# A change to a kernel

A Trainium2 kernel in raw Bass. Each change is traced through the code before it is run; then its result is given, and at the end why.

## The inputs

From the reference program:

~~~python
kernel_name = 'mk_gnn_ffn_d1_gnn_r8_1947c7'
~~~

The reference program's inputs, by name, type and shape:

~~~text
x: float32 [2500, 512]
src: int32 [40000]
dst: int32 [40000]
L0_gnn_W_e: float32 [8, 512, 64]
L0_gnn_W_r: float32 [8, 512, 64]
L0_gnn_a: float32 [8, 320]
L0_ffn_Wg: float32 [512, 8]
L0_ffn_W1: float32 [8, 512, 256]
L0_ffn_b1: float32 [8, 256]
L0_ffn_W2: float32 [8, 256, 512]
L0_ffn_b2: float32 [8, 512]
~~~

## The kernel

This version passes the check below. Parts that the changes do not touch are left out, as marked.

~~~python
from contextlib import ExitStack
import concourse.bass as bass
from concourse import mybir
F32 = mybir.dt.float32
BF16 = mybir.dt.bfloat16
I32 = mybir.dt.int32
U32 = mybir.dt.uint32
ALU = mybir.AluOpType
ACT = mybir.ActivationFunctionType
AX_X = mybir.AxisListType.X
P = 128
N = 2500
F = 512
NB = -(-N // P)
TAIL = N - (NB - 1) * P
HEADS = 8
D = F // HEADS
CH = F // P
# ... lines 19 to 22 left out
GT = 4
# ... lines 24 to 28 left out
LC = GT * P
TW = F + HEADS
# ... lines 31 to 36 left out
EXPERTS = 8
HID = 256
HCH = HID // P
NT = (2 * N + EXPERTS * (P - 1)) // P
STAT_ENDS = (8, 15, NB)
STAT_PARTS = (slice(0, 4), slice(4, 12), slice(12, NB))
RING, FLAT, LRING, SOON = 5, 3, 4, 1
# ... lines 44 to 46 left out
AHEAD = 6
HOME = GT * TW + F
WIDE_AT = (GT - 1) * TW
ROWS_ROOM = 2 * CH * LC * 2 + (RING - FLAT) * HOME
SLOTS = 2
HW = D + 1
# ... lines 53 to 62 left out
    def sb(self, name, shape, dt=F32):
        return self.ctx.enter_context(self.nc.sbuf_tensor(name, shape, dt))
# ... lines 65 to 84 left out
def project_and_sort(nc, k, sem, x, src, dst, we, wr, a, table_d, both_d, he_d, local_d):
    x_sb, hrs = k["x_sb"], k["hrs"]
    XB, SB, XT, AR = 6, 6, 4, 4
    with ExitStack() as ctx:
        s = Space(nc, ctx)
        part_of = lambda n: k["rows"][:, n * CH * F:(n + 1) * CH * F]
        w_e = part_of(0).rearrange("p (c f) -> p c f", c=CH)
        w_r = part_of(1).rearrange("p (c f) -> p c f", c=CH)
        a_all = s.sb("a_all", [P, HEADS, 4 * D])
        prod = part_of(2).rearrange("p (c h d) -> p c h d", c=CH, h=HEADS)
        lin = s.sb("lin", [P, CH, 2 * HEADS])
        dif = s.sb("dif", [P, CH, HEADS])
# ... lines 97 to 102 left out
        xt = part_of(3).rearrange("p (r c n) -> p r c n", r=XT, c=CH)
        row = k["rows"][:, 4 * CH * F:4 * CH * F + XB * TW].rearrange("p (r w) -> p r w", r=XB)
        xn = k["rows"][:, 4 * CH * F + XB * TW:4 * CH * F + XB * TW + 2 * F].rearrange("p (r f) -> p r f", r=2)
        he = s.sb("he", [P, 2, F])
        sq = s.sb("sq", [P, SB, HEADS, D])
        own = s.sb("own", [P, 2, HEADS])
        lin_sb = s.sb("lin_sb", [P, XB, 2 * HEADS])
        lin_src = s.sb("lin_src", [P, NB, HEADS])
        lin_rest = s.sb("lin_rest", [P, NB, HEADS])
# ... lines 112 to 155 left out
        def on_sync(sp):
# ... lines 157 to 161 left out
            for c in range(CH):
                sp.dma_start(w_r[:, c, :].rearrange("p (h d) -> p h d", h=HEADS),
                             wr[:, c * P:(c + 1) * P, :].rearrange("h p d -> p h d")).then_inc(wrin, 16)
            for c in range(CH):
                sp.dma_start(w_e[:, c, :].rearrange("p (h d) -> p h d", h=HEADS),
# ... lines 167 to 245 left out
        def on_scalar(act):
# ... lines 247 to 265 left out
            def turned(b):
# ... lines 267 to 269 left out
                act.copy(xt[:, b % XT, :, :], t_ps[:, b % 2, :].rearrange("p (c n) -> p c n", c=CH)).then_inc(xt_ready, 1)
# ... lines 271 to 292 left out
            def keep_lin(b):
                act.wait_ge(lin_done, b + 1)
                act.copy(lin_sb[:, b % XB, :], l_ps[:, 0:2 * HEADS]).then_inc(lin_ready, 1)
# ... lines 296 to 324 left out
        def on_tensor(pe):
# ... lines 326 to 332 left out
            def project_r(b):
# ... lines 334 to 336 left out
                for c in range(CH):
                    if b == 0:
                        pe.wait_ge(wrin, 16 * CH)
                    done = pe.matmul(r_ps[:, b % 2, :], xt[:, b % XT, c, :], w_r[:, c, :], start=(c == 0), stop=(c == CH - 1))
# ... lines 341 to 343 left out
            def project_e(b):
# ... lines 345 to 348 left out
                for c in range(CH):
                    done = pe.matmul(e_ps[:, b % 2, :], xt[:, b % XT, c, :], w_e[:, c, :], start=(c == 0), stop=(c == CH - 1))
# ... lines 351 to 353 left out
            def project_lin(b):
# ... lines 355 to 357 left out
                for c in range(CH):
                    last = pe.matmul(l_ps[:, 0:2 * HEADS], xt[:, b % XT, c, :], lin[:, c, :], start=(c == 0), stop=(c == CH - 1))
# ... lines 360 to 402 left out
        def on_vector(dve):
# ... lines 404 to 422 left out
            def weigh():
# ... lines 424 to 426 left out
                w4e = w_e[:, :, :].rearrange("p c (h d) -> p c h d", h=HEADS)
                w4r = w_r[:, :, :].rearrange("p c (h d) -> p c h d", h=HEADS)
                for w, piece, out in ((w4r, 2, dif[:, :, :]), (w4e, 0, lin[:, :, 0:HEADS]), (w4e, 1, lin[:, :, HEADS:])):
                    link(dve.tensor_tensor(prod[:, :, :, :], w, bcast(a_all[:, :, piece * D:(piece + 1) * D], 1, CH), ALU.mult))
                    link(dve.tensor_reduce(out, prod[:, :, :, :], AX_X, ALU.add))
                mark(dve.tensor_tensor(lin[:, :, 0:HEADS], lin[:, :, 0:HEADS], dif[:, :, :], ALU.subtract))
                dve.tensor_tensor(lin[:, :, HEADS:], lin[:, :, HEADS:], dif[:, :, :], ALU.add).then_inc(linr, 1)
                link(dve.tensor_scalar(a_all[:, :, 3 * D:], a_all[:, :, 3 * D:], 0.5, None, ALU.mult))
            def finish(i):
# ... lines 436 to 442 left out
                mark(dve.tensor_tensor(lin_src[:, b:b + 2, :], terms[:, :, 0:HEADS], own[:, :, :], ALU.add))
                dve.tensor_tensor(row[:, b % XB:b % XB + 2, F:TW], terms[:, :, HEADS:], own[:, :, :], ALU.add).then_inc(row_ready, 1)
# ... lines 445 to 587 left out
def score_edges(nc, k, sem, a, table_d, both_d, local_d, he_d, early_d):
# ... lines 589 to 591 left out
    with ExitStack() as ctx:
        s = Space(nc, ctx)
        half = 2 * CH * LC
        ab, uv = (k["rows"][:, n * half:(n + 1) * half].rearrange("p (r c j) -> p r c j", r=2, c=CH) for n in range(2))
        gd_more = k["rows"][:, 2 * half:].rearrange("p (r w) -> p r w", w=HOME)
        home_of = lambda n: k["gd"][:, n % RING, :] if n % RING < FLAT else gd_more[:, n % RING - FLAT, :]
        rows_of = lambda n: home_of(n)[:, 0:GT * TW].rearrange("p (t w) -> p t w", w=TW)
        spread = k["spread"]
        hot = s.sb("hot_t", [P, 2, LC], BF16)
        home = k["x_sb"][:, :, :].rearrange("p b f -> p (b f)")[:, FLAT * HOME:]
        first = home[:, 0:LC]
        lin_sum = s.sb("lin_sum", [P, GT, HEADS])
# ... lines 604 to 625 left out
        early_out = [sem(f"early_out{j}") for j in range(RING)]
# ... lines 627 to 630 left out
        def on_sync(sp):
            def keep_early(n):
                tg, st = order[n]
                lo = (st * TG + tg) * P
                sp.wait_ge(got[n % RING], 16 * GT * (n // RING + 1))
                sp.dma_start(early_d[lo:lo + P, :], home_of(n)[:, GT * TW:]).then_inc(early_out[n % RING], 16)
# ... lines 637 to 646 left out
            for j in range(RING):
                sp.wait_ge(early_out[j], 16 * len(range(j, G, RING)))
# ... lines 649 to 651 left out
        def on_gpsimd(pool):
            for n in range(SOON, G):
                tg, st = order[n]
                r = n % RING
                if n >= RING:
                    pool.wait_ge(dturned, CH * (n - RING) + CH)
                    pool.wait_ge(extras, n - RING + 1)
                    pool.wait_ge(early_out[r], 16 * (n // RING))
# ... lines 660 to 664 left out
            for j in range(FLAT, RING):
                pool.wait_ge(early_out[j], 16 * len(range(j, G, RING)))
# ... lines 667 to 674 left out
        def on_vector(dve):
            link = k["dve_chain"].on(dve)
            mark = k["dve_chain"].mark
            def one_hot(n):
                dve.wait_ge(locs[n % LRING], 16 * (n // LRING + 1))
                dve.tensor_scalar(hot[:, n % 2, :], spread[:, n % LRING, :], k["line"][:, :], None, ALU.is_equal).then_inc(hots, 1)
            def subtract(n, t):
                if t == 0:
                    dve.wait_ge(got[n % RING], 16 * GT * (n // RING + 1))
# ... lines 684 to 689 left out
            def add_lin(n):
# ... lines 691 to 693 left out
                dve.tensor_reduce(lin_sum[:, :, :], lin_ps[:, n % 2, 0:GT * 3 * HEADS].rearrange("p (t i h) -> p t h i", t=GT, i=3),
# ... lines 695 to 715 left out
            def strip_scores(tg, step):
                lo, hi = tg * LC, (tg + 1) * LC
                if step == 0:
                    dve.wait_ge(kept, tg + 1)
                    link(dve.scalar_tensor_tensor(al[:, lo:hi], al[:, lo:hi], SLOPE, al[:, lo:hi], ALU.mult, ALU.max))
                if step == 1:
                    before = -BIG if tg == 0 else fw[:, lo - 1:lo]
                    link(dve.tensor_tensor_scan(fw[:, lo:hi], pen[:, lo:hi], al[:, lo:hi], before, ALU.add, ALU.max))
                if step == 2:
                    link(dve.tensor_tensor(first, al[:, lo:hi], lead[:, lo:hi], ALU.add))
                if step == 3:
# ... lines 727 to 730 left out
            for n in range(G + 2):
# ... lines 732 to 754 left out
                for step in range(4):
                    if n >= STRIPS + 4 + step and (n - 4 - step) % STRIPS == 0 and n - 4 - step < G:
                        strip_scores((n - 4 - step) // STRIPS - 1, step)
            for step in range(4):
                strip_scores(TG - 1, step)
# ... lines 760 to 783 left out
        def on_tensor(pe):
# ... lines 785 to 799 left out
            def fetch(n, t, blk):
# ... lines 801 to 803 left out
                h = hot[:, n % 2, t * P:(t + 1) * P]
# ... lines 805 to 809 left out
                pe.matmul(lin_ps[:, n % 2, t * 3 * HEADS:(t + 1) * 3 * HEADS], h,
# ... lines 811 to 832 left out
                for c in range(CH):
                    if n == G - 1 or c == 0:
                        pe.wait_ge(vr, CH * n + (c + 1 if n == G - 1 else CH))
                    last = pe.matmul(sc_ps[32 * c:32 * (c + 1), :], heads[:, column], uv[:, n % 2, c, :],
                                     start=(st == 0), stop=final, tile_position=(0, 32 * c), skip_group_check=True)
                last.then_inc(red, 1)
            for n in range(G + 2):
                if n < G:
                    blocks = blocks_of(n)
                if 0 <= n - PICK_AT <= TG:
                    pick(n - PICK_AT)
                for t in range(GT):
                    if n < G:
                        fetch(n, t, blocks[t])
                    if 1 <= n <= G:
                        turn(n - 1, t)
                    if t == 2 and n >= 2:
                        reduce(n - 2)
            pe.wait_ge(ask, 1)
            for c in range(4):
                last = pe.transpose(lin_row[0:1, c * P:(c + 1) * P], ends[:, c:c + 1], k["ident"][:, :])
            last.then_inc(rows_up, 1)
            pe.wait_ge(ask, 2)
            for c in range(2):
                last = pe.transpose(gs_ps[:, 0, c:c + 1], cin[:, c, :, :, :].rearrange("p c s h -> p (c s h)"), k["ident"][0:1, 0:1])
            last.then_inc(cols_down, 1)
            for n in range(TG):
                tg = TG - 1 - n
                pe.wait_ge(exped, n + 1)
                if n >= 2:
                    pe.wait_ge(att_kept, n - 1)
                for t in range(GT):
                    lo = tg * LC + t * P
                    last = pe.transpose(d_ps[:, n % 2, t * P:(t + 1) * P], al[:, lo:lo + P], k["ident"][:, :])
                last.then_inc(att_turned, 1)
        def on_scalar(act):
            act.wait_ge(k["extracted"], 3)
            def weigh(n, c):
                j = n % 2
                act.wait_ge(dturned, CH * n + c + 1)
                if n >= 2:
                    act.wait_ge(red, n - 1)
                act.activation(ab[:, j, c, :], d_ps[:, c % 2, :], ACT.Abs).then_inc(abr, 1)
                act.wait_ge(abr, CH * n + c + 1)
                act.activation(uv[:, j, c, :], ab[:, j, c, :], ACT.Identity, bias=raw[:, 0, c:c + 1],
                               scale=raw[:, 1, c:c + 1]).then_inc(ur, 1)
            def keep(tg):
                act.wait_ge(red, STRIPS * (tg + 1))
                act.copy(al[:, tg * LC:(tg + 1) * LC], sc_ps[:, :]).then_inc(kept, 1)
            for n in range(G + 1):
                if n < G:
                    for c in range(CH):
                        weigh(n, c)
                if n >= STRIPS and n % STRIPS == 0:
                    keep(n // STRIPS - 1)
            for n in range(TG):
                tg = TG - 1 - n
                act.wait_ge(shift_done, n + 1)
                act.activation(al[:, tg * LC:(tg + 1) * LC], al[:, tg * LC:(tg + 1) * LC], ACT.Exp).then_inc(exped, 1)
                if n >= 1:
                    act.wait_ge(att_turned, n)
                    act.copy(att[:, (tg + 1) * GT:(tg + 2) * GT, :, :, :].rearrange("p t c s h -> p (t c s h)"),
                             d_ps[:, (n - 1) % 2, :]).then_inc(att_kept, 1)
            act.wait_ge(att_turned, TG)
            act.copy(att[:, 0:GT, :, :, :].rearrange("p t c s h -> p (t c s h)"), d_ps[:, (TG - 1) % 2, :]).then_inc(att_kept, 1)
        return dict(sync=on_sync, gpsimd=on_gpsimd, scalar=on_scalar, tensor=on_tensor, vector=on_vector)
def sum_messages(nc, k, sem, x, he_d, early_d, wg, xn_d):
    RING, ROWS = 4, AHEAD
    GB = 4
    LAST = STAT_ENDS[-2]
    COPIED_BY_DVE = (NB - 3, NB - 1)
    by_dve = lambda b: sum(c <= b for c in COPIED_BY_DVE)
    x_sb, acc, att = k["x_sb"], k["acc"], k["att"]
    accs = acc.rearrange("p (b h w) -> p b h w", h=HEADS, w=HW)
    st = k["st"]
    with ExitStack() as ctx:
        s = Space(nc, ctx)
        g = k["msg_rows"].rearrange("p r (t c h d) -> p r t c h d", t=GT, c=CH, h=2)
        msg = s.sb("msg", [P, RING, GT * HEADS * HW])
        msgs = msg[:, :, :].rearrange("p r (t c h w) -> p r t c h w", t=GT, c=CH, h=2)
        halves = msg[:, :, :].rearrange("p r (t j w) -> p r t j w", t=GT, j=2)
        hot = s.sb("hot", [P, RING, GT, P])
        small = k["rows"][:, ROWS * GT * F:]
        rden = small[:, 0:NB * HEADS].rearrange("p (b h) -> p b h", h=HEADS)
        mv = s.sb("mv2", [P, NB, 2])
        move = s.sb("move2", [P, NB])
        var = s.sb("var2", [P, NB])
        root = s.sb("root2", [P, NB])
        rstd = s.sb("rstd2", [P, NB])
        not_before = s.sb("tiles_not_before", [P, Q])
        through = s.sb("tiles_through", [P, 1])
        through_i = s.sb("tiles_through_i", [1, P], I32)
        turn_i = s.sb("block_turn_i", [1, Q], I32)
        none = s.sb("no_sums", [P, 1])
        wg_sb = small[:, NB * HEADS:NB * HEADS + CH * 32].rearrange("p (c e) -> p c e", c=CH)
        sum_parts = small[:, NB * HEADS + CH * 32:NB * HEADS + CH * 32 + 32]
        lt = hot[:, 0:2, :, :].rearrange("p r t n -> p r (t n)")
        xn = k["rows"][:, 0:NB * F].rearrange("p (b f) -> p b f", f=F)
        xt = msg[:, 0:2, 0:CH * GB * P].rearrange("p r (c n) -> p r c n", c=CH)
        m_ps = s.ps("m_ps", [P, SLOTS, 2, F])
        t_ps = s.ps("t_ps2", [P, 2, F])
        g_ps = s.ps("g_ps", [P, NB, EXPERTS])
        l_ps = m_ps[:, 0, :, :]
        half_of = lambda ap: ap.rearrange("p (j h) w -> p j (h w)", j=2)
        hots, summed = sem("m_weights_then_hots"), sem("m_tiles_summed_and_one")
        made = sem("m_made")
        got = k["msg_rows_in"]
        xback, clear = sem("x_back"), sem("x_tail_clear")
        freed, evacuated, ends_counted, ends_turned, ends_ready = sem("slot_free"), sem("block_out"), sem("turns_then_ends_counted"), sem("ends_turned"), sem("ends_ready")
        rden_ready, scaled, xadd, stats = sem("rden_ready"), sem("acc_scaled"), sem("x_added"), sem("stats2")
        rready, rdone, normed, wgin, gate_made = sem("var_ready2"), sem("root_done2"), sem("norm_ready2"), sem("wg_in"), sem("gate_constants")
        xn_ready, xn_late, tp, xt_ready, gated = sem("xn_ready2"), sem("xn_late"), sem("x_turned2"), sem("xt_ready2"), sem("gated")
        scaled_act, xt_late = sem("acc_scaled_by_act"), sem("xt_ready_by_dve")
        SCALED_BY_ACT = (2, 4, 7, 9, 12, 14)
        logit, kept = sem("logit_parts_done"), sem("logit_parts_kept")
        first_tile = message_tile
        loaded = k["msg_row_loaded"]
        rows_landed = lambda n: 16 * (GT - 1) * (n // ROWS + 1)
        row_loaded = lambda n: 16 * (n // ROWS + 1)
        slot_of = lambda o: (o + 1) % SLOTS
        def wait_normal(eng, b):
            if b < LAST:
                eng.wait_ge(xn_ready, b + 1)
            else:
                eng.wait_ge(xn_late, b - LAST + 1)
        with nc.Block() as block:
            @block.sync
            def _(sp):
                for n in range(AHEAD, G):
                    r, lo = n % ROWS, first_tile(n) // GT * P
                    sp.wait_ge(made, GT * (n - ROWS + 1))
                    sp.dma_start(g[:, r, GT - 1, :, :, :].rearrange("p c h d -> p (c h d)"), early_d[lo:lo + P, :]).then_inc(loaded[r], 16)
                    b = n - 2 * AHEAD
                    if 0 <= b < NB:
                        if b == NB - 1:
                            sp.wait_ge(clear, 1)
                        rows = P if b < NB - 1 else TAIL
                        sp.dma_start(x_sb[0:rows, b, :], x[b * P:b * P + rows, :]).then_inc(xback, 16)
                    if b == NB:
                        sp.wait_ge(gate_made, 1)
                        sp.dma_start(wg_sb[:, :, 0:EXPERTS], wg.rearrange("(c p) e -> p c e", p=P)).then_inc(wgin, 16)
                for b in range(0, NB, 2):
                    wait_normal(sp, b + 1)
                    if b + 1 >= LAST > b:
                        wait_normal(sp, b)
                    sp.dma_start(xn_d[b * P:(b + 2) * P, :].rearrange("(b p) f -> p b f", p=P),
                                 xn[:, b:b + 2, :]).then_inc(k["xn_out"], 16)
                sp.wait_ge(k["xn_out"], 16 * (NB // 2))
            @block.gpsimd
            def _(pool):
                pool.memset(wg_sb[:, :, :], 0.0).then_inc(gate_made, 1)
                pool.memset(sum_parts[:, :], 0.0).then_inc(gate_made, 1)
                pool.wait_ge(gate_made, 2)
                for c in range(CH):
                    pool.affine_select(out=sum_parts[:, :], in_=sum_parts[:, :], compare_op=ALU.not_equal, fill=1.0,
                                       base=-32 * c, pattern=[[-1, 32]], channel_multiplier=1).then_inc(gate_made, 1)
                    pool.wait_ge(gate_made, c + 3)
                for n in range(AHEAD, G):
                    r, q = n % ROWS, first_tile(n)
                    pool.wait_ge(made, GT * (n - ROWS + 1))
                    for t in range(GT - 1):
                        pool.indirect_dma_start(g[:, r, t, :, :, :].rearrange("p c h d -> p (c h d)"), None, he_d,
                                                bass.IndirectOffsetOnAxis(ap=k["target"][:, q + t:q + t + 1], axis=0)).then_inc(got[r], 16)
                pool.wait_ge(rden_ready, 1)
                for b in range(NB):
                    if b in SCALED_BY_ACT:
                        continue
                    row = accs[:, b, :, 0:D]
                    pool.tensor_tensor(row, row, bcast(rden[:, b, :], 2, D), ALU.mult).then_inc(scaled, 1)
            @block.scalar
            def _(act):
                act.wait_ge(ends_ready, 1)
                for o in range(NB):
                    end = act.value_load(through_i[0:1, o:o + 1], min_val=1, max_val=Q + 1)
                    act.wait_ge(summed, end)
                    sums = m_ps[:, slot_of(o), :, 0:HEADS // 2 * HW]
                    act.copy(half_of(accs[:, NB - 1 - o, :, :]), sums).then_inc(evacuated, 1)
                    if o + SLOTS < NB:
                        act.wait_ge(evacuated, o + 1)
                        act.copy(sums, none[:, :].unsqueeze(2).to_broadcast([P, 2, HEADS // 2 * HW])).then_inc(freed, 1)
# ... lines 1013 to 1020 left out
                def turned(b):
                    act.wait_ge(tp, b + 1)
                    group, t = b // GB, b % GB
                    if group >= 2 and t == 0:
                        act.wait_ge(logit, group - 1)
                    act.copy(xt[:, group % 2, :, t * P:(t + 1) * P],
                             t_ps[:, b % 2, :].rearrange("p (c n) -> p c n", c=CH)).then_inc(xt_ready, 1)
                def keep(group):
# ... lines 1029 to 1031 left out
                    act.copy(lt[:, group % 2, :], l_ps[:, group % 2, :]).then_inc(kept, 1)
                act.wait_ge(rden_ready, 1)
                for b in SCALED_BY_ACT:
                    for h in range(HEADS):
# ... lines 1036 to 1039 left out
                for b in range(NB):
# ... lines 1041 to 1047 left out
                    if b % GB == 1 and b > GB:
                        keep(b // GB - 1)
                keep(NB // GB - 1)
            @block.vector
            def _(dve):
# ... lines 1053 to 1055 left out
                for slot in range(SLOTS):
                    dve.memset(m_ps[:, slot, :, 0:HEADS // 2 * HW], 0.0).then_inc(freed, 1)
# ... lines 1058 to 1062 left out
                def weigh(n, t):
                    r, tg, strip = n % RING, (G - 1 - n) % TG, (G - 1 - n) // TG
# ... lines 1065 to 1067 left out
                for n in range(G):
                    r, tg, strip = n % RING, (G - 1 - n) % TG, (G - 1 - n) // TG
                    if n >= RING:
                        dve.wait_ge(summed, GT * (n - RING + 1) + 1)
                    q = first_tile(n)
                    dve.tensor_tensor(hot[:, r, :, :], bcast(k["iota"][:, :], 1, GT), bcast(k["local"][:, q:q + GT], 2, P),
# ... lines 1074 to 1094 left out
                for b in range(NB + 1):
                    if b < NB:
# ... lines 1097 to 1100 left out
                        row = x_sb[:, b, :].rearrange("p (h d) -> p h d", h=HEADS)
# ... lines 1102 to 1120 left out
                for b in COPIED_BY_DVE:
                    dve.wait_ge(tp, b + 1)
                    dve.wait_ge(logit, b // GB - 1)
                    dve.tensor_copy(xt[:, b // GB % 2, :, b % GB * P:(b % GB + 1) * P],
                                    t_ps[:, b % 2, :].rearrange("p (c n) -> p c n", c=CH)).then_inc(xt_late, 1)
                dve.wait_ge(gated, NB // GB)
                dve.tensor_copy(k["logits"][:, :, :], g_ps[:, :, :])
            @block.tensor
            def _(pe):
# ... lines 1130 to 1132 left out
                for n in range(G):
                    r, q = n % RING, first_tile(n)
                    _, turn = nc.values_load_multi_w_load_instructions(
                        turn_i[0:1, q:q + GT], engines=[mybir.EngineType.PE], min_val=1, max_val=NB)
                    for t in range(GT - 1, -1, -1):
# ... lines 1138 to 1141 left out
                        for j in range(2):
                            last = pe.matmul(m_ps[:, bass.ds(turn[t] & (SLOTS - 1), 1), j, 0:HEADS // 2 * HW].rearrange("p a f -> p (a f)"),
                                             hot[:, r, t, :], halves[:, r, t, j, :], start=False, stop=True, skip_group_check=True)
# ... lines 1145 to 1149 left out
                def logits(group):
                    wait_turned((group + 1) * GB - 1)
                    if group >= 2:
                        pe.wait_ge(kept, group - 1)
                    for c in range(CH):
                        last = pe.matmul(l_ps[32 * c:32 * (c + 1), group % 2, :], wg_sb[:, c, :], xt[:, group % 2, c, :],
                                         start=True, stop=True, tile_position=(0, 32 * c), skip_group_check=True)
                    last.then_inc(logit, 1)
                def turn_back(group):
                    pe.wait_ge(kept, group + 1)
                    for t in range(GB):
                        last = pe.matmul(g_ps[:, group * GB + t, :], lt[:, group % 2, t * P:(t + 1) * P], sum_parts[:, 0:EXPERTS],
# ... lines 1162 to 1165 left out
                for b in range(NB):
# ... lines 1167 to 1172 left out
                    if b % GB == 0 and b >= GB:
                        logits(b // GB - 1)
                    if b % GB == GB - 1 and b >= GB:
                        turn_back(b // GB - 1)
                logits(NB // GB - 1)
                turn_back(NB // GB - 1)
def route(nc, k, sem, w1, b1, w2, b2):
    with ExitStack() as ctx:
        s = Space(nc, ctx)
        NT2 = NT + NT % 2
# ... lines 1183 to 1220 left out
        empty_i = s.sb("empty_i", [P, NT], I32)
        empty = s.sb("empty", [P, NT])
        taken = s.sb("taken", [P, 2, NT])
        whose = s.sb("whose", [P, NT])
        second = s.sb("second", [P, NT])
        ti = s.sb("tile_i", [P, NT2], I32)
        tf = s.sb("tile_f", [P, NT])
        tile_bf = s.sb("tile_bf", [P, NT2], BF16)
        cmp = s.sb("cmp2", [P, NT, EXPERTS - 1])
        te = s.sb("te", [P, NT])
# ... lines 1231 to 1238 left out
        with nc.Block() as block:
# ... lines 1240 to 1249 left out
            def _(pool):
                pool.iota(token_i[:, :], pattern=[[P, NB]], base=0, channel_multiplier=1).then_inc(ids, 1)
                pool.iota(order_i[:, :], pattern=[[1, 2 * NB]], base=1, channel_multiplier=0).then_inc(ids, 1)
                pool.iota(empty_i[:, :], pattern=[[1, NT]], base=(2 * NB + 1) * P, channel_multiplier=NT).then_inc(ids, 1)
# ... lines 1254 to 1258 left out
                pool.tensor_copy(tf[:, :], ti[:, 0:NT]).then_inc(ids, 1)
# ... lines 1260 to 1300 left out
            def _(dve):
# ... lines 1302 to 1310 left out
                link(dve.tensor_scalar(nowhere[:, :], valid[:, :], float(-NT * P), float(NT * P), ALU.mult, ALU.add))
# ... lines 1312 to 1314 left out
                link(dve.tensor_tensor(g[:, :, :], lg[:, :, :], ex3(v3[:, :]), ALU.mult))
                def pick(src, n):
                    m = mask[:, n, :, :]
                    link(dve.tensor_reduce(best[:, n, :], src[:, :, :], AX_X, ALU.max))
                    link(dve.tensor_tensor(m, src[:, :, :], ex3(best[:, n, :]), ALU.is_equal))
                    link(dve.tensor_tensor(m, m, bcast(rankw[:, :], 1, NB), ALU.mult))
                    link(dve.tensor_reduce(v3[:, :], m, AX_X, ALU.max))
                    link(dve.tensor_tensor(m, m, ex3(v3[:, :]), ALU.is_equal))
                pick(g, 0)
                link(dve.scalar_tensor_tensor(tmp[:, :, :], mask[:, 0, :, :], -2.0, g[:, :, :], ALU.mult, ALU.add))
                pick(tmp, 1)
                for n in range(2):
                    link(dve.tensor_tensor(mask[:, n, :, :], mask[:, n, :, :], ex3(valid[:, :]), ALU.mult))
                link(dve.tensor_tensor(used[:, :, :].rearrange("p e b -> p b e"), mask[:, 0, :, :], mask[:, 1, :, :], ALU.add))
                dve.tensor_reduce(count[:, :], used[:, :, :], AX_X, ALU.add).then_inc(counted, 1)
                flat = lambda ap: ap.rearrange("p e b -> p (e b)")
                link(dve.tensor_tensor_scan(flat(slot[:, :, :]), flat(gate[:, :, :]), flat(used[:, :, :]), 0.0, ALU.mult, ALU.add))
                link(dve.tensor_tensor(slot[:, :, :], slot[:, :, :], used[:, :, :], ALU.subtract))
                dve.wait_ge(offsets_then_slots, 1)
                link(dve.tensor_scalar(bi[:, :], c_ps[:, 1, 0:EXPERTS], float(P - 1), None, ALU.add))
                link(dve.tensor_scalar(bi[:, :], bi[:, :], 7, None, ALU.logical_shift_right))
                link(dve.tensor_copy(nt[:, :], bi[:, :]))
                link(dve.tensor_tensor_scan(ends[:, :], ones[:, 0:EXPERTS], nt[:, :], 0.0, ALU.mult, ALU.add))
                link(dve.tensor_tensor(start[:, :], ends[:, :], nt[:, :], ALU.subtract))
                link(dve.scalar_tensor_tensor(base[:, :], start[:, :], float(P), c_ps[:, 0, 0:EXPERTS], ALU.mult, ALU.add))
                link(dve.tensor_tensor(slot[:, :, :], slot[:, :, :], bcast(base[:, :], 2, NB), ALU.add))
                for n in range(2):
                    link(dve.tensor_tensor(picked[:, :, :], mask[:, n, :, :], slot[:, :, :].rearrange("p e b -> p b e"), ALU.mult))
                    link(dve.tensor_reduce(by_rank[:, n, :], picked[:, :, :], AX_X, ALU.add))
                mark(dve.tensor_tensor(pos[:, 0, :], by_rank[:, 0, :], by_rank[:, 1, :], ALU.min))
                link(dve.tensor_tensor(pos[:, 1, :], by_rank[:, 0, :], by_rank[:, 1, :], ALU.max))
                link(dve.tensor_tensor(pos[:, :, :], pos[:, :, :], bcast(nowhere[:, :], 1, 2), ALU.add))
                link(dve.tensor_copy(posi[:, 0, :], pos[:, :, :].rearrange("p n b -> p (n b)")))
                link(dve.tensor_scalar(posi[:, 2, :], posi[:, 0, :], 7, None, ALU.logical_shift_right))
                twos = lambda ap: ap.rearrange("p (n two) -> p n two", two=2)
                link(dve.tensor_copy(tile[:, :, :], bcast(posi[:, 2, :], 2, 2)))
                link(dve.tensor_tensor(in_tile[:, :, :, :], bcast(twos(tile_bf[:, :]), 1, 2 * NB), bcast(tile[:, :, :], 2, NT2 // 2),
                                       ALU.is_equal))
                link(dve.tensor_tensor(parts[:, 0, :, :, :], in_tile[:, :, :, :], bcast(order[:, :, :], 2, NT2 // 2), ALU.mult))
                every = lambda ap: ap.rearrange("p i t two -> p (i t two)")
                dve.tensor_scalar(every(parts[:, 1, :, :, :]), every(in_tile[:, :, :, :]), k["line"][:, :], None,
                                  ALU.mult).then_inc(parts_then_lanes, 1)
                link(dve.tensor_scalar(posi[:, 1, :], posi[:, 0, :], P - 1, None, ALU.bitwise_and))
                link(dve.tensor_copy(within[:, :, :], bcast(posi[:, 1, :], 2, 2)))
                for n in range(2):
                    cols = slice(n * NB, (n + 1) * NB)
                    dve.tensor_tensor(at_lane[:, cols, :, :], bcast(twos(lane[:, :]), 1, NB), bcast(within[:, cols, :], 2, P // 2),
                                      ALU.is_equal).then_inc(parts_then_lanes, 1)
                link(dve.tensor_tensor(cmp[:, :, :], bcast(tf[:, :], 2, EXPERTS - 1), bcast(start[:, 1:], 1, NT), ALU.is_ge))
                link(dve.tensor_reduce(te[:, :], cmp[:, :, :], AX_X, ALU.add))
                link(dve.tensor_copy(k["tile_expert"][:, :], te[:, :]))
                link(dve.tensor_tensor(v3[:, :], best[:, 0, :], best[:, 1, :], ALU.add))
                link(dve.tensor_scalar(v3[:, :], v3[:, :], 1e-6, None, ALU.add))
                link(dve.reciprocal(v3[:, :], v3[:, :]))
                link(dve.tensor_tensor(best[:, :, :], best[:, :, :], bcast(v3[:, :], 1, 2), ALU.mult))
                mark(dve.tensor_tensor(first_low[:, 0, :], by_rank[:, 0, :], by_rank[:, 1, :], ALU.is_le))
                link(dve.tensor_tensor(first_low[:, 1, :], by_rank[:, 0, :], by_rank[:, 1, :], ALU.is_gt))
                for c in range(2):
                    mark(dve.tensor_tensor(halves[:, c, 0, :], best[:, 0, :], first_low[:, c, :], ALU.mult))
                    link(dve.tensor_tensor(halves[:, c, 1, :], best[:, 1, :], first_low[:, 1 - c, :], ALU.mult))
                link(dve.tensor_tensor(k["share"][:, :, :], halves[:, :, 0, :], halves[:, :, 1, :], ALU.add))
                mark(dve.tensor_scalar(ahead_f[:, 0, :], tf[:, 0:4], -1.0, start[:, EXPERTS - 1:EXPERTS], ALU.mult, ALU.add))
                link(dve.tensor_scalar(ahead_f[:, 1, :], tf[:, 0:4], -1.0, ends[:, EXPERTS - 1:EXPERTS], ALU.mult, ALU.add))
                link(dve.tensor_scalar(ahead_i[:, :, :], ahead_f[:, :, :], 3.0, None, ALU.add))
                link(dve.tensor_scalar(ahead_i[:, :, :], ahead_i[:, :, :], 2, None, ALU.logical_shift_right))
                link(dve.tensor_copy(ahead_f[:, :, :], ahead_i[:, :, :]))
                link(dve.tensor_scalar(k["tiles_done"][:, :, :], ahead_f[:, :, :], 1.0, 16.0, ALU.max, ALU.mult))
                dve.wait_ge(offsets_then_slots, 2)
                link(dve.tensor_copy(taken[:, :, :], s_ps[:, :, 0:NT]))
                link(dve.tensor_scalar(second[:, :], taken[:, 0, :], float(NB) + 0.5, float(-NB * P), ALU.is_ge, ALU.mult))
                link(dve.scalar_tensor_tensor(whose[:, :], taken[:, 0, :], float(P), taken[:, 1, :], ALU.mult, ALU.add))
                link(dve.tensor_scalar(whose[:, :], whose[:, :], float(-P), None, ALU.add))
                link(dve.tensor_tensor(second[:, :], whose[:, :], second[:, :], ALU.add))
                link(dve.tensor_scalar(k["slots"][:, :, 0], second[:, :], 0.0, None, ALU.max))
                link(dve.scalar_tensor_tensor(empty[:, :], taken[:, 0, :], 0.5, empty[:, :], ALU.is_lt, ALU.mult))
                dve.tensor_tensor(k["slots"][:, :, 1], whose[:, :], empty[:, :], ALU.add)
def experts(nc, k, sem, xn_d, pairs_d):
    R = 4
    w1, w2, b1, b2 = k["w1_sb"], k["w2_sb"], k["b1_sb"], k["b2_sb"]
    with ExitStack() as ctx:
        s = Space(nc, ctx)
        token = s.sb("token_ix", [P, R], U32)
        pair = s.sb("pair_ix", [P, R], U32)
        xr = s.sb("xr", [P, R, F])
        xt = s.sb("xt3", [P, 2, CH, P])
        bias = s.sb("hid_bias", [P, 2, HCH])
        up_w = s.sb("up_w", [P, 2, CH, HID])
        ht = s.sb("hid_t", [P, 2, HCH, P])
        y = s.sb("y", [P, R, F])
        xt_ps = s.ps("xt3_ps", [P, 2, F])
        h_ps = s.ps("h_ps", [P, 2, 512])
        y_ps = s.ps("y_ps", [P, 2, F])
        gix, six = sem("token_ready"), sem("pair_ready")
        got = [sem(f"tokens_in{j}") for j in range(R)]
        y_out = [sem(f"y_out{j}") for j in range(R)]
        turned, up_ready, xtr, up_done, bias_ready = sem("xr_turned"), sem("up_w_ready"), sem("xt3_ready"), sem("up_done"), sem("bias_ready")
        ht_ready, down_done, y_ready = sem("hid_t_ready"), sem("down_done"), sem("y_ready")
        def expert_of(n, engine):
            _, (e,) = nc.values_load_multi_w_load_instructions(
                k["tile_expert"][0:1, bass.ds(n, 1)], engines=[engine], min_val=0, max_val=EXPERTS - 1,
                skip_runtime_bounds_check_because="a tile's expert counts comparisons with EXPERTS - 1 experts")
            return e
        def tiles(eng, step, last):
            rounds = (last - 3) // R
            for n in range(R):
                step(n, n, 0)
            with eng.Fori(1, rounds) as i:
                for r in range(R):
                    step(R * i + r, r, i)
            for n in range(R * rounds, last):
                step(n, n % R, n // R)
        def on_gpsimd(pool):
            def gather(n, r):
                if isinstance(n, int) and n < R:
                    where = k["slots"].bitcast(U32)[:, n, 0:1]
                else:
                    pool.tensor_copy(token[:, r:r + 1], k["slots"][:, bass.ds(n, 1), 0]).then_inc(gix, 1)
                    pool.wait_ge(gix, n - R + 1)
                    pool.nop(nofuse=True)
                    where = token[:, r:r + 1]
                pool.indirect_dma_start(xr[:, r, :], None, xn_d,
                                        bass.IndirectOffsetOnAxis(ap=where, axis=0)).then_inc(got[r], 16)
            def scatter(n, r, i):
                if not (isinstance(i, int) and i == 0):
                    pool.wait_ge(y_out[r], 16 * i)
                pool.tensor_copy(pair[:, r:r + 1], k["slots"][:, bass.ds(n, 1), 1]).then_inc(six, 1)
                pool.wait_ge(six, n + 1)
                pool.wait_ge(y_ready, n + 1)
                pool.nop(nofuse=True)
                pool.indirect_dma_start(pairs_d, bass.IndirectOffsetOnAxis(ap=pair[:, r:r + 1], axis=0),
                                        y[:, r, :], None).then_inc(y_out[r], 16)
            for n in range(R):
                gather(n, n)
            def step(n, r, i):
                if not (isinstance(n, int) and n + R >= NT):
                    pool.wait_ge(turned, n + 1)
                    gather(n + R, r)
                scatter(n, r, i)
            step(0, 0, 0)
            step(1, 1, 0)
            step(2, 2, 0)
            step(3, 3, 0)
            rounds = NT // R - 1
            with pool.Fori(1, rounds) as i:
                for r in range(R):
                    step(R * i + r, r, i)
            for n in range(R * rounds, NT):
                step(n, n % R, n // R)
        def on_tensor(pe):
            def turn(n, r, i):
                j = r % 2
                pe.wait_ge(got[r], 16 * i + 16)
                if not (isinstance(n, int) and n < 2):
                    pe.wait_ge(xtr, n - 1)
                for c in range(CH):
                    last = pe.transpose(xt_ps[:, j, c * P:(c + 1) * P], xr[:, r, c * P:(c + 1) * P], k["ident"][:, :])
                last.then_inc(turned, 1)
            def up(n, j):
                pe.wait_ge(xtr, n + 1)
                pe.wait_ge(up_ready, n + 1)
                if not (isinstance(n, int) and n < 2):
                    pe.wait_ge(ht_ready, n - 1)
                for h in range(HCH):
                    for c in range(CH):
                        last = pe.matmul(h_ps[:, j, h * P:(h + 1) * P],
                                         up_w[:, j, c, h * P:(h + 1) * P],
                                         xt[:, j, c, :], start=(c == 0), stop=(c == CH - 1))
                last.then_inc(up_done, 1)
            def down(n, j):
                e = expert_of(n, mybir.EngineType.PE)
                pe.wait_ge(ht_ready, n + 1)
                if not (isinstance(n, int) and n < 2):
                    pe.wait_ge(y_ready, n - 1)
                for c in range(HCH):
                    last = pe.matmul(y_ps[:, j, :], ht[:, j, c, :],
                                     w2[:, bass.ds(e, 1), c, :].rearrange("p a f -> p (a f)"),
                                     start=(c == 0), stop=(c == HCH - 1))
                last.then_inc(down_done, 1)
            def step(n, r, i):
                j = r % 2
                known = isinstance(n, int)
                if not (known and n >= NT):
                    turn(n, r, i)
                if not (known and (n == 0 or n > NT)):
                    up(n - 1, 1 - j)
                if not (known and n < 2):
                    down(n - 2, j)
            pe.wait_ge(k["weights_in"], 16 * (2 * EXPERTS + 1))
            tiles(pe, step, NT + 2)
        def on_scalar(act):
            act.wait_ge(k["weights_in"], 16 * (2 * EXPERTS + 1))
            def step(n, r, i):
                j = r % 2
                known = isinstance(n, int)
                if not (known and n >= NT):
                    e = expert_of(n, mybir.EngineType.Activation)
                    if not (known and n < 2):
                        act.wait_ge(up_done, n - 1)
                    act.copy(up_w[:, j, :, :], w1[:, bass.ds(e, 1), :, :].rearrange("p a c h -> p (a c) h")).then_inc(up_ready, 1)
                    act.wait_ge(turned, n + 1)
                    act.copy(xt[:, j, :, :], xt_ps[:, j, :].rearrange("p (c n) -> p c n", c=CH)).then_inc(xtr, 1)
                if not (known and (n == 0 or n > NT)):
                    act.wait_ge(up_done, n)
                    act.wait_ge(bias_ready, n)
                    if not (known and n < 3):
                        act.wait_ge(down_done, n - 2)
                    for h in range(HCH):
                        last = act.activation(ht[:, 1 - j, h, :], h_ps[:, 1 - j, h * P:(h + 1) * P], ACT.Gelu,
                                              bias=bias[:, 1 - j, h:h + 1])
                    last.then_inc(ht_ready, 1)
            tiles(act, step, NT + 2)
        def on_vector(dve, add_lower_rows):
            dve.wait_ge(k["weights_in"], 16 * (2 * EXPERTS + 1))
            def step(n, r, i):
                j = r % 2
                known = isinstance(n, int)
                if not (known and (n == 0 or n > NT)):
                    e = expert_of(n - 1, mybir.EngineType.DVE)
                    if not (known and n < 3):
                        dve.wait_ge(ht_ready, n - 2)
                    dve.tensor_copy(bias[:, 1 - j, :], b1[:, bass.ds(e, 1), :].rearrange("p a h -> p (a h)")).then_inc(bias_ready, 1)
                if not (known and n < 2):
                    e = expert_of(n - 2, mybir.EngineType.DVE)
                    q = (r - 2) % R
                    dve.wait_ge(down_done, n - 1)
                    if not (known and n - 2 < R):
                        dve.wait_ge(y_out[q], 16 * (i if r >= 2 else i - 1))
                    dve.tensor_tensor(y[:, q, :], y_ps[:, j, :],
                                      b2[:, bass.ds(e, 1), :].rearrange("p a f -> p (a f)"), ALU.add).then_inc(y_ready, 1)
            for n in range(2 * R):
                step(n, n % R, n // R)
            rounds = NT // R - 1
            with dve.Fori(2, rounds) as i:
                for r in range(R):
                    step(R * i + r, r, i)
            for n in range(R * rounds, NT + 1):
                step(n, n % R, n // R)
            add_lower_rows()
            step(NT + 1, (NT + 1) % R, (NT + 1) // R)
        return dict(gpsimd=on_gpsimd, tensor=on_tensor, scalar=on_scalar, vector=on_vector, y_out=y_out, depth=R)
def combine(nc, k, sem, y_out, depth, pairs_d, out):
# ... lines 1556 to 1559 left out
    assert (2 * N + (EXPERTS - 1) * (P - 1)) // P <= NT - 1
# ... lines 1561 to 1578 left out
    def on_sync(sp):
        def load(rows, c, b, to, landed):
            row = (c * NB + b) * P
            sp.dma_start(rows, pairs_d[row:row + (to - b) * P, :].rearrange("(b p) f -> p b f", p=P)).then_inc(landed, 16)
        def load_tail(rows, c, landed):
            row = (c * NB + NB - 1) * P
            sp.dma_start(rows, pairs_d[row:row + TAIL, :]).then_inc(landed, 16)
        done = [[sp.value_load(k["tiles_done"][0:1, c, r:r + 1], min_val=16, max_val=16 * len(range(r, NT, depth)))
# ... lines 1587 to 1612 left out
        for r in range(depth):
            sp.wait_ge(y_out[r], 16 * len(range(r, NT, depth)))
# ... lines 1615 to 1631 left out
    def add(dve, rows, c, b):
        dve.scalar_tensor_tensor(x_sb[part(b), b, :], rows[part(b), :], k["share"][part(b), c, b:b + 1],
# ... lines 1634 to 1647 left out
def kernel_body(nc, x, src, dst, we, wr, a, wg, w1, b1, w2, b2, out):
# ... lines 1649 to 1655 left out
    pairs_d = dram("pairs_d", [(2 * NB + NT) * P, F], F32)
    with ExitStack() as ctx:
# ... lines 1658 to 1666 left out
        k["xn_out"] = sem("xn_out")
        with ExitStack() as graph:
            e = Space(nc, graph)
            room = e.sb("room", [P, NB * 3 * F // 2])
            k.update(
                target=e.sb("target", [P, Q], U32), local=e.sb("local", [P, Q]), tile_block_i=e.sb("tile_block_i", [P, Q], I32),
                hrs=room[:, :].bitcast(BF16).rearrange("p (b t f) -> p b t f", b=NB, t=3),
                acc=room[:, 0:NB * HEADS * HW],
                att=room[:, NB * HEADS * HW:NB * HEADS * HW + SQ * CH * 32].rearrange("p (t c s h) -> p t c s h", t=SQ, c=CH, h=2),
            )
            k["rows"] = e.sb("rows", [P, ROWS_ROOM])
            k["msg_rows"] = k["rows"][:, 0:AHEAD * GT * F].rearrange("p (r w) -> p r w", r=AHEAD)
            k["msg_rows_in"] = [sem(f"m_rows_in{r}") for r in range(AHEAD)]
            k["msg_row_loaded"] = [sem(f"m_row_loaded{r}") for r in range(AHEAD)]
            with ExitStack() as scoring:
                e = Space(nc, scoring)
                k.update(
                    pick=e.sb("pick", [P, TG + 1, CH, 16, 2], BF16),
                    lins=e.sb("lins", [P, NB, 3, HEADS], BF16),
# ... lines 1686 to 1695 left out
                k["rows_in"], k["locals_in"] = [sem(f"rows_in{j}") for j in range(RING)], [sem(f"locals_in{j}") for j in range(LRING)]
# ... lines 1697 to 1724 left out
        with ExitStack() as ffn:
            w = Space(nc, ffn)
            k.update(
                slots=w.sb("slots", [P, NT, 2], I32),
                tile_expert=w.sb("tile_expert", [P, NT], I32),
# ... lines 1730 to 1775 left out
~~~

## The check

Each version is built for the chip and then run in the instruction-level simulator with its race detector on. The run must end, and the outputs must be finite and agree with the reference within bounds. A version can fail by a data race, a semaphore race, a deadlock, NaN or inf, wrong values, a read of memory that it has not written, or a refusal by the build. The simulator fills memory that was never written with NaN and refuses most reads of bytes that still belong to an earlier tile.

## Change 1, to the kernel above

~~~diff
--- before.py
+++ after.py
@@ -908,10 +908,10 @@
     with ExitStack() as ctx:
         s = Space(nc, ctx)
         g = k["msg_rows"].rearrange("p r (t c h d) -> p r t c h d", t=GT, c=CH, h=2)
-        msg = s.sb("msg", [P, RING, GT * HEADS * HW])
+        msg = s.sb("msg", [P, RING, GT * HEADS * HW], mybir.dt.float32r)
         msgs = msg[:, :, :].rearrange("p r (t c h w) -> p r t c h w", t=GT, c=CH, h=2)
         halves = msg[:, :, :].rearrange("p r (t j w) -> p r t j w", t=GT, j=2)
-        hot = s.sb("hot", [P, RING, GT, P])
+        hot = s.sb("hot", [P, RING, GT, P], mybir.dt.float32r)
         small = k["rows"][:, ROWS * GT * F:]
         rden = small[:, 0:NB * HEADS].rearrange("p (b h) -> p b h", h=HEADS)
         mv = s.sb("mv2", [P, NB, 2])
@@ -926,9 +926,9 @@
         none = s.sb("no_sums", [P, 1])
         wg_sb = small[:, NB * HEADS:NB * HEADS + CH * 32].rearrange("p (c e) -> p c e", c=CH)
         sum_parts = small[:, NB * HEADS + CH * 32:NB * HEADS + CH * 32 + 32]
-        lt = hot[:, 0:2, :, :].rearrange("p r t n -> p r (t n)")
+        lt = k["rows"][:, 4096:5120].rearrange("p (r n) -> p r n", r=2)
         xn = k["rows"][:, 0:NB * F].rearrange("p (b f) -> p b f", f=F)
-        xt = msg[:, 0:2, 0:CH * GB * P].rearrange("p r (c n) -> p r c n", c=CH)
+        xt = k["rows"][:, 0:4096].rearrange("p (r c n) -> p r c n", r=2, c=CH)
         m_ps = s.ps("m_ps", [P, SLOTS, 2, F])
         t_ps = s.ps("t_ps2", [P, 2, F])
         g_ps = s.ps("g_ps", [P, NB, EXPERTS])
~~~

### Trace

1. The diff, in order.
- `msg` becomes float32r. Shape `[P, 4, 4*8*65]` and 4 bytes per element are unchanged; `msgs` and `halves` follow.
- `hot` becomes float32r, `[P, 4, 4, 128]`, same bytes.
- `lt` moves from `hot[:, 0:2]` to `k["rows"][:, 4096:5120]`, viewed `[P, 2, 512]`.
- `xt` moves from `msg[:, 0:2, 0:2048]` to `k["rows"][:, 0:4096]`, viewed `[P, 2, 4, 512]`.
- No semaphore, wait, PSUM tensor or loop is altered.

2. Shapes and bounds. `ROWS_ROOM` = 2\*4\*512\*2 + 2\*HOME, with HOME = 4\*520 + 512 = 2592, so 13376 columns. Both new views end by 5120, inside it. ROWS = AHEAD = 6, so `small` starts at 6\*4\*512 = 12288. `rden`, `wg_sb` and `sum_parts` end at 12608, so neither new view touches them. No allocation grows.

3. Does the dtype change leave a mixed matmul? The summing matmul takes `hot[:, r, t, :]` and `halves[:, r, t, j, :]`, both float32r, into 4\*65 = 260 fp32 columns, inside one bank of 512. `logits` takes `wg_sb` and `xt`, both F32 through `rows`; `turn_back` takes `lt` and `sum_parts`, both F32. The pairs agree. The writers of `msg` (`weigh`, lines 1063 to 1067, among them) are partly left out. The Trainium skill does not say whether an engine write in float32r is refused, so only a residual chance of a refusal stays here.

4. Who else owns columns 0:5120 of `rows`? First `g`, the message rows, columns 0:12288. Its last use is in the summing phase, which comes before the norm. Second, `xn = k["rows"][:, 0:NB * F]`, columns 0:10240, block b at 512b to 512b+511. So `xt[:, 0]` covers xn blocks 0 to 3, `xt[:, 1]` blocks 4 to 7, `lt[:, 0]` block 8 and `lt[:, 1]` block 9. All are live in the same phase as `xt` and `lt`. The question is whether waits separate the two uses.

5. First trip, b = 0. `turned(0)` does `act.wait_ge(tp, 1)`, then copies to `xt[:, 0, :, 0:128]`. In columns of `rows` this is 0:128, 512:640, 1024:1152 and 1536:1664, the first quarter of xn blocks 0, 1, 2 and 3. The printed wait on `tp` says only that block 0 has been transposed. For group 0 no wait on `logit` applies.

6. Reader one, the store. Sync does `wait_normal(sp, 1)`, that is `xn_ready >= 2`, then `sp.dma_start(xn_d[...], xn[:, 0:2, :])` with `then_inc(k["xn_out"], 16)`. The only printed wait in this function on `xn_out` is Sync's own last line, for 16\*10. `turned` waits on `tp` and, from group 2, on `logit`; neither is raised by the store. Can `logit` close it by another road? It is raised by PE after `wait_turned` and `kept`, with no DMA in that chain. So the ACT write of columns 0:128 and 512:640 and the DMA read of the same bytes are unordered. The later store of blocks 2 and 3 reads 1024:1152 and 1536:1664, which `turned(8)` writes again, with the same gap.

7. Reader two, the transposes. Each block b is turned by PE out of `xn` into `t_ps[:, b % 2]`; those lines (1167 to 1172) are left out, but `tp` counts one per block. The double-buffered `t_ps` allows PE to transpose block 1 once it is normalised, while ACT copies block 0 over part of xn block 1. Either the bytes of block 1 are already consumed or they are destroyed; `tp >= 1` does not say. Blocks 2 and 3 are in the same position, and a write into them before their norm would instead be overwritten, spoiling `xt` group 0 before `logits(0)`.

8. Middle trip, b = 5. `keep(0)` copies to `lt[:, 0]`, columns 4096:4608, which is xn block 8. `turn_back(0)` reads it after PE has passed b = 7, on `kept >= 1`. The norm of block 8 writes the same columns; the printed code contains no wait holding that norm until `turn_back(0)` or holding `keep(0)` until block 8 is stored. Group 1, b = 4 to 7, writes columns 2048:4096 over blocks 4 to 7 likewise.

9. Last trip. The DVE copies for b = 17 and 19 wait on `tp` and `logit` >= 3. They write `xt[:, 0]`, again without a wait on `xn_out`. The early stores have probably landed by then, but probability is not order.

10. Weighing. Space, bounds and matmul dtypes hold on the printed lines. The overlay of `xt` and `lt` on live `xn` has no closing wait. The race detector should meet the ACT copy of `turned(0)` against the `xn_d` store or the transpose of a following block, before any output is compared. Wrong `xn_d` rows and logits would follow if the race went unreported. A build refusal over float32r writes ranks next. The forecast is a data race.

Verdict before the run: it fails with a data race (chance of passing: 3 in 100).

### Result

The version failed with a data race.

~~~text
RaceCondition: Single-core race (core 0)
WRITE(rows) without proper synchronization with prior op READ(rows) that updates xn_out to 16, but this WRITE only waited on xn_out >= 0. The prior op is SDMA packets on HWDGE queue of SP (qSPDynamicHW) engines 0,1,2,3,4,5,6,7,8,9,10,11,12,13,14,15 (#334 on engine 0).
Prior Instruction I-21066 :  SP DMACopy wait:S[xn_ready2]>=2 out=[dt.float32@xn_d_set:[[512, 128], [65536, 2], [1, 512]]] in=[dt.float32@rows_set:[[13376, 128], [512, 2], [1, 512]]] queue=qSPDynamicHW mode=Copy oob_is_err=True cce_op=AluOpType.bypass single_packet=False ant_dge_precooked=True  update:S[xn_out]+=16
Current Instruction I-22218 : ACT TensorCopy wait:S[x_turned2]>=1 out=[dt.float32@rows_set:[[13376, 128], [512, 4], [1, 128]]] in=[dt.float32@t_ps2_set:[[1024, 128], [1, 512]]]  update:S[xt_ready2]++1
~~~

## Trying a fix

Step 6 found this: the prior read is the `xn[:, 0:2, :]` store, `xn_out` its unawaited completion, and the ACT write is `turned(0)` into `xt`. Disjoint bytes cure it and the PE overlap of step 7; waiting on stores alone would leave later blocks overwritten.

~~~diff
--- before.py
+++ after.py
@@ -927,7 +927,7 @@
         wg_sb = small[:, NB * HEADS:NB * HEADS + CH * 32].rearrange("p (c e) -> p c e", c=CH)
         sum_parts = small[:, NB * HEADS + CH * 32:NB * HEADS + CH * 32 + 32]
-        lt = k["rows"][:, 4096:5120].rearrange("p (r n) -> p r n", r=2)
+        lt = k["rows"][:, NB * F:NB * F + 2 * GB * P].rearrange("p (r n) -> p r n", r=2)
         xn = k["rows"][:, 0:NB * F].rearrange("p (b f) -> p b f", f=F)
-        xt = k["rows"][:, 0:4096].rearrange("p (r c n) -> p r c n", r=2, c=CH)
+        xt = k["after_acc"][:, 0:2 * CH * GB * P].rearrange("p (r c n) -> p r c n", r=2, c=CH)
         m_ps = s.ps("m_ps", [P, SLOTS, 2, F])
         t_ps = s.ps("t_ps2", [P, 2, F])
@@ -1674,4 +1674,5 @@
                 acc=room[:, 0:NB * HEADS * HW],
                 att=room[:, NB * HEADS * HW:NB * HEADS * HW + SQ * CH * 32].rearrange("p (t c s h) -> p t c s h", t=SQ, c=CH, h=2),
+                after_acc=room[:, NB * HEADS * HW:],
             )
             k["rows"] = e.sb("rows", [P, ROWS_ROOM])
~~~

`xt` takes 4096 of the 4960 `room` columns behind `acc`; `lt` takes `rows` columns 10240:11264, between `xn` and `small`. Both are disjoint from `xn`. Their older contents, `att` and message rows, are likely consumed before `tp` rises, though left-out weighing lines decide that. No allocation grows. A left-out late reader, or float32r sums outside the bounds, remains possible; a pass is more likely. Chance of passing: 77 in 100.

The patched version passed the check.

By their columns `xt` and `lt` now share no bytes with `xn`; the pass shows that the race is no longer reported and that the float32r sums stay within the bounds on the inputs checked; the patched version was not run on a chip. It cures the fault without added waits and keeps the whole dtype change, giving up only `xt`'s place in `rows` and the columns first chosen there for `lt`. That `att` and the message rows are dead by then was a guess at left-out lines; the check reported no conflict there. The two moves were not tested separately.

## Why change 1 failed

The deciding rule agrees with the DMA page of the Trainium skill: a DMA's full completion count shows that it is done, and issue order does not. The ten stores share `xn_out`, so with later stores in flight a wait for 16 alone could be filled in part by their increments. Before the change `xt` and `lt` lay in `msg` and `hot`, allocations apart from `rows`, so the store needed no wait against them. A chip could be harmed too: a late store would send transposed values to `xn_d`, which the experts gather. Not run.

The trace in hindsight. The forecast of the trace was right, and step 6 decided it on the columns of step 5. A false statement: step 6 says `logit` "is raised by PE after `wait_turned` and `kept`"; `logits` waits on `kept` only for `group >= 2`, so `logits(0)` and `logits(1)` carry no `kept` wait of their own. Its "no DMA in that chain" also goes further than the printed lines: `logits` reads `wg_sb`, which a DMA loads on `wgin`, and any wait for that load is left out; Sync issues the load before the stores, so it does not order them. The conclusion stands. Step 3's doubt is settled: the float32r version was built, and the patched version passed with both dtypes kept. Steps 7 and 8 rest partly on left-out PE, DVE and `keep` lines; the transposes of later `xn` blocks and the `lt` overlay on blocks 8 and 9 were not reported.

To carry over. When a scratch view is moved onto another buffer, list every tensor still viewing those columns and check that each new access is ordered, directly or through other waits, against every conflicting read and write there. For a DMA that stores from them, a later write can get that order from its completion semaphore.
